# A change to a kernel

A Trainium2 kernel in raw Bass. Each change is traced through the code before it is run; then its result is given, and at the end why.

## The inputs

The reference program's inputs, by name, type and shape:

~~~text
x: float32 [4, 512, 256]
ctx_1024: float32 [4, 512, 256]
L0_attn_norm_w: float32 [2, 256]
L0_attn_in_proj_w: float32 [2, 1024, 256]
L0_attn_conv_w: float32 [2, 512, 4]
L0_attn_conv_b: float32 [2, 512]
L0_attn_x_proj_w: float32 [2, 48, 512]
L0_attn_dt_w: float32 [2, 512, 16]
L0_attn_dt_b: float32 [2, 512]
L0_attn_A_log: float32 [2, 512, 16]
L0_attn_Dp: float32 [2, 512]
L0_attn_out_w: float32 [2, 256, 512]
L0_xattn_Wq: float32 [256, 256]
L0_xattn_bq: float32 [256]
L0_xattn_Wk: float32 [256, 256]
L0_xattn_bk: float32 [256]
L0_xattn_Wv: float32 [256, 256]
L0_xattn_bv: float32 [256]
L0_xattn_Wo: float32 [256, 256]
L0_xattn_bo: float32 [256]
L0_ffn_Wg: float32 [256, 8]
L0_ffn_Wu: float32 [8, 256, 512]
L0_ffn_Wd: float32 [8, 512, 256]
L0_ffn_W1: float32 [256, 512]
L0_ffn_W2: float32 [512, 256]
~~~

## The kernel

This version passes the check below. Parts that the changes do not touch are left out, as marked.

~~~python
from contextlib import ExitStack
import numpy as np
import concourse.bass as bass
from concourse import mybir
ALU = mybir.AluOpType
ACT = mybir.ActivationFunctionType
AX = mybir.AxisListType
F32 = mybir.dt.float32
U32 = mybir.dt.uint32
P = 128
BETA = 0.6
EPS = 1e-5
NSTATE = 16
NTAP = 4
QC = P - NSTATE
HEADS, HDIM = 16, 16
HROW = 32
EXPERTS = 8
SP_MAX = 40.0
class Sem:
    def __init__(self, nc, ctx, name):
        self.handle = ctx.enter_context(nc.semaphore(name))
        self.count = 0
class Queue:
    def __init__(self, nc, ctx, name, engine):
        self.engine, self.waited = engine, {}
        self.sem = Sem(nc, ctx, "done_" + name)
    def wait(self, *marks):
        for m in marks:
            if m is None or self.waited.get(m[0], 0) >= m[1]:
                continue
            self.waited[m[0]] = m[1]
            self.engine.wait_ge(m[0].handle, m[1])
    def do(self, f):
        f(self.engine)
    def mark(self, f):
        self.sem.count += 1
        f(self.engine).then_inc(self.sem.handle, 1)
        return (self.sem, self.sem.count)
    def load(self, sem, f):
        sem.count += 16
        f(self.engine).then_inc(sem.handle, 16)
        return (sem, sem.count)
    def last(self):
        return (self.sem, self.sem.count) if self.sem.count else None
def build(nc, d, out, upto=3):
    B, S, D = d["x"].shape
    T = B * S
    NT, TB_, KD = T // P, S // P, D // P
    L = 2
    DI = d["conv_w"].shape[1]
    ET = DI // P
    RANK = 16
    NCH = -(-S // QC)
    CH = [min(QC, S - c * QC) for c in range(NCH)]
    WPAD = NCH * QC + NSTATE
    GN = 4
    F = d["W1"].shape[1]
    FT = F // P
    with ExitStack() as ctx:
# ... lines 61 to 63 left out
        ALLQ = (pe, dve, act, pool, sp)
        def sb(c, name, shape, dt=F32):
            return c.enter_context(nc.sbuf_tensor(name, shape, dt))
        def sem(name):
            return Sem(nc, ctx, name)
        def load(name, dst, src, *after):
            sp.wait(*after)
            return sp.load(sem("ld_" + name), lambda e: e.dma_start(dst, src))
        def phase_border():
            marks = [q.last() for q in ALLQ]
            for q in ALLQ:
                q.wait(*marks)
        psum = ctx.enter_context(nc.psum_tensor("psum", [P, 8, 512], F32))
        ident = sb(ctx, "ident", [P, P])
        xm = sb(ctx, "xm", [P, NT, D])
        stat = sb(ctx, "stat", [P, NT, 12])
# ... lines 80 to 103 left out
        with ExitStack() as mc:
            w_in = sb(mc, "w_in", [P, L, KD, 2 * DI])
            w_xp = sb(mc, "w_xp", [P, L, ET, RANK + 2 * NSTATE])
            w_dt = sb(mc, "w_dt", [RANK, L, DI])
            w_out = sb(mc, "w_out", [P, L, ET, D])
            w_cv = sb(mc, "w_cv", [P, L, ET, NTAP])
            vecs = sb(mc, "vecs", [P, L, 3, ET])
            normw = sb(mc, "normw", [P, L, KD])
            alog = sb(mc, "alog", [P, L, ET, NSTATE])
            aneg = sb(mc, "aneg", [P, L, ET, NSTATE])
            toep = sb(mc, "toep", [P, QC])
            keep = sb(mc, "keep", [P, 1])
            carry_id = sb(mc, "carry_id", [P, NCH, NSTATE])
            xs = sb(mc, "xs", [P, TB_, D])
            xnT = sb(mc, "xnT", [P, KD, S])
            xraw = sb(mc, "xraw", [P, ET, NTAP - 1 + S])
            uw = sb(mc, "uw", [P, ET, WPAD])
            xbs = sb(mc, "xbs", [P, 2, ET, WPAD])
            sz = sb(mc, "sz", [P, 2, ET, S])
            delta = sb(mc, "delta", [P, 2, ET, S])
            dlr = sb(mc, "dlr", [RANK, S])
            uT = sb(mc, "uT", [P, 2, NCH, DI])
            bcol = sb(mc, "bcol", [P, 2, NCH, NSTATE])
            bend = sb(mc, "bend", [P, NCH, NSTATE])
            ccol = sb(mc, "ccol", [P, 2, TB_, NSTATE])
            NG = NSTATE // GN
            filt = sb(mc, "filt", [P, 2, NCH, GN, QC])
            yacc = sb(mc, "yacc", [P, TB_, DI])
            NDA, NH = 3, 10
            dA = sb(mc, "dA", [P, NDA, S])
            hst = sb(mc, "hst", [P, NH, S])
            wt = {}
            for name, dst in (("normw", normw), ("w_in", w_in), ("w_cv", w_cv), ("vecs", vecs), ("w_xp", w_xp),
# ... lines 137 to 139 left out
            m_zero = [pool.mark(lambda e: e.memset(xraw[:], 0.0)), pool.mark(lambda e: e.memset(uw[:], 0.0)),
                      pool.mark(lambda e: e.memset(xbs[:], 0.0))]
            act.wait(wt["alog"])
            m = act.mark(lambda e: e.activation(aneg[:], alog[:], ACT.Exp))
            dve.wait(m)
            m_aneg = dve.mark(lambda e: e.tensor_scalar(aneg[:], aneg[:], -1.0, None, ALU.mult))
            v_free, t_free, x_free = [None] * 3, [None] * 3, [None] * 2
            cnt = {"v": 0, "t": 0, "x": 0}
            def bank(kind, base, free):
                i = cnt[kind] % len(free)
                cnt[kind] += 1
                pe.wait(free[i])
                return i, psum[:, base + i, :]
            def xbank():
                return bank("x", 6, x_free)
            def transpose4(dst, srcs):
                for j, s in enumerate(srcs):
                    f = lambda e, j=j, s=s: e.transpose(dst[:, j * P:(j + 1) * P], s, ident[:])
                    if j < len(srcs) - 1:
                        pe.do(f)
                return pe.mark(f)
# ... lines 161 to 167 left out
            def front(k):
# ... lines 169 to 174 left out
                for t in range(TB_):
                    m = act.mark(lambda e, t=t: e.activation(xs[:, t, :], xm[:, t0 + t, :], ACT.Square,
                                                             accum_out=stat[:, t0 + t, 10:11]))
# ... lines 178 to 180 left out
                dve.wait(m)
                m = dve.mark(lambda e: e.reciprocal(stat[:, t0:t0 + TB_, 9], stat[:, t0:t0 + TB_, 8]))
                dve.wait(m)
                for t in range(TB_):
                    m = dve.mark(lambda e, t=t: e.tensor_scalar(xs[:, t, :], xm[:, t0 + t, :], stat[:, t0 + t, 9:10],
                                                                None, ALU.mult))
                pe.wait(m)
                yield
                for kt in range(KD):
                    i, bk = xbank()
                    m = transpose4(bk, [xs[:, t, kt * P:(kt + 1) * P] for t in range(TB_)])
                    me["xs_read"] = m
                    dve.wait(m, prev.get("xnT_read"), wt["normw"])
                    x_free[i] = dve.mark(lambda e, kt=kt, bk=bk: e.tensor_scalar(xnT[:, kt, :], bk, normw[:, l, kt:kt + 1],
                                                                                 None, ALU.mult))
                yield
                pe.wait(x_free[i], wt["w_in"])
                act.wait(*m_zero, prev.get("xraw_read"), old.get("sz_read"))
                dve.wait(wt["w_cv"], prev.get("uw_read"), *m_zero)
                conv = []
                for m8 in range(2 * ET):
                    i, bk = xbank()
                    for kt in range(KD):
                        f = lambda e, kt=kt, bk=bk, m8=m8: e.matmul(bk, w_in[:, l, kt, m8 * P:(m8 + 1) * P], xnT[:, kt, :],
                                                                    start=kt == 0, stop=kt == KD - 1)
                        m = pe.mark(f) if kt == KD - 1 else pe.do(f)
                    act.wait(m)
                    if m8 < ET:
                        x_free[i] = act.mark(lambda e, bk=bk, m8=m8: e.copy(xraw[:, m8, NTAP - 1:], bk))
                        dve.wait(x_free[i])
                        dst = uw[:, m8, NSTATE:NSTATE + S]
                        m = dve.mark(lambda e, m8=m8, dst=dst: e.tensor_scalar(dst, xraw[:, m8, 0:S], w_cv[:, l, m8, 0:1], None, ALU.mult))
                        for tap in range(1, NTAP):
                            dve.wait(m)
                            m = dve.mark(lambda e, m8=m8, dst=dst, tap=tap: e.scalar_tensor_tensor(
                                out=dst, in0=xraw[:, m8, tap:tap + S], scalar=w_cv[:, l, m8, tap:tap + 1], in1=dst,
                                op0=ALU.mult, op1=ALU.add))
                        conv.append(m)
                    else:
                        x_free[i] = act.mark(lambda e, bk=bk, m8=m8: e.activation(sz[:, par, m8 - ET, :], bk, ACT.Silu))
                    if m8 % 2:
                        yield
                me["xnT_read"] = m_z = pe.last()
                me["sz"] = act.last()
                act.wait(old.get("xbs_read"), wt["vecs"])
                for m4 in range(ET):
                    act.wait(conv[m4])
                    m = act.mark(lambda e, m4=m4: e.activation(xbs[:, par, m4, NSTATE:NSTATE + S], uw[:, m4, NSTATE:NSTATE + S],
                                                               ACT.Silu, bias=vecs[:, l, 0, m4:m4 + 1]))
                me["xbs"] = m
                pe.wait(m, wt["w_xp"])
                yield
                i, bk = xbank()
                for kt in range(ET):
                    f = lambda e, kt=kt, bk=bk: e.matmul(bk[0:RANK, :], w_xp[:, l, kt, 0:RANK], xbs[:, par, kt, NSTATE:NSTATE + S],
                                                         start=kt == 0, stop=kt == ET - 1)
                    m = pe.mark(f) if kt == ET - 1 else pe.do(f)
                act.wait(m, prev.get("dlr_read"))
                x_free[i] = m_dlr = act.mark(lambda e, bk=bk: e.copy(dlr[:], bk[0:RANK, :]))
                i, bk = xbank()
                for c in range(NCH):
                    for kt in range(ET):
                        f = lambda e, c=c, kt=kt, bk=bk: e.matmul(
                            bk[:, c * NSTATE:(c + 1) * NSTATE], xbs[:, par, kt, c * QC:c * QC + P],
                            w_xp[:, l, kt, RANK:RANK + NSTATE], start=kt == 0, stop=kt == ET - 1)
                        pe.do(f)
                for t in range(TB_):
                    for kt in range(ET):
                        f = lambda e, t=t, kt=kt, bk=bk: e.matmul(
                            bk[:, (NCH + t) * NSTATE:(NCH + t + 1) * NSTATE],
                            xbs[:, par, kt, NSTATE + t * P:NSTATE + (t + 1) * P],
                            w_xp[:, l, kt, RANK + NSTATE:], start=kt == 0, stop=kt == ET - 1)
                        m = pe.mark(f) if (t, kt) == (TB_ - 1, ET - 1) else pe.do(f)
                dve.wait(m, wt["keep"], wt["carry_id"], old.get("bcol_read"), old.get("ccol_read"))
                m = dve.mark(lambda e, bk=bk: e.scalar_tensor_tensor(
                    out=bcol[:, par].rearrange("p c n -> p (c n)"), in0=bk[:, 0:NCH * NSTATE], scalar=keep[:, 0:1],
                    in1=carry_id[:].rearrange("p c n -> p (c n)"), op0=ALU.mult, op1=ALU.add))
                me["bcol"] = m
                x_free[i] = me["ccol"] = dve.mark(lambda e, bk=bk: e.tensor_copy(
                    ccol[:, par].rearrange("p c n -> p (c n)"), bk[:, NCH * NSTATE:(NCH + TB_) * NSTATE]))
                dve.wait(m, wt["toep"], prev.get("bend_read"))
                m_bend = dve.mark(lambda e: e.tensor_scalar(bend[:], bcol[:, par], toep[:, QC - 1:QC], None, ALU.mult))
                yield
                pe.wait(m_dlr, wt["w_dt"])
                dve.wait(wt["vecs"], me["xnT_read"], old.get("delta_read"))
                for m4 in range(ET):
                    i, bk = xbank()
                    m = pe.mark(lambda e, m4=m4, bk=bk: e.matmul(bk, w_dt[:, l, m4 * P:(m4 + 1) * P], dlr[:], start=True, stop=True))
                    dve.wait(m)
                    m = dve.mark(lambda e, m4=m4, bk=bk: e.tensor_scalar(delta[:, par, m4, :], bk, vecs[:, l, 1, m4:m4 + 1], None, ALU.add))
                    x_free[i] = m
                    dve.wait(m, conv[-1])
                    m = dve.mark(lambda e, m4=m4: e.tensor_scalar(xraw[:, m4, NTAP - 1:], delta[:, par, m4, :], SP_MAX, None, ALU.min))
                me["dlr_read"] = pe.last()
                yield
                act.wait(m)
                m = act.mark(lambda e: e.activation(xraw[:, :, NTAP - 1:], xraw[:, :, NTAP - 1:], ACT.Exp))
                act.wait(m)
                m = act.mark(lambda e: e.activation(xraw[:, :, NTAP - 1:], xraw[:, :, NTAP - 1:], ACT.Ln, bias=1.0))
                dve.wait(m)
                yield
                m = dve.mark(lambda e: e.tensor_tensor(delta[:, par], delta[:, par], xraw[:, :, NTAP - 1:], ALU.max))
                me["delta"] = me["xraw_read"] = m
                pool.wait(m, me["xbs"], *m_zero)
                m = pool.mark(lambda e: e.tensor_tensor(uw[:, :, NSTATE:NSTATE + S], delta[:, par],
                                                        xbs[:, par, :, NSTATE:NSTATE + S], ALU.mult))
                pe.wait(m)
                act.wait(old.get("uT_read"))
                yield
                for c in range(NCH):
                    i, bk = xbank()
                    m = transpose4(bk, [uw[:, et, c * QC:c * QC + P] for et in range(ET)])
                    act.wait(m)
                    x_free[i] = act.mark(lambda e, c=c, bk=bk: e.copy(uT[:, par, c, :], bk))
                    if c % 2:
                        yield
                me["uw_read"] = pe.last()
                pe.wait(m_bend)
                for c in range(NCH - 1):
                    i, bk = xbank()
                    pe.wait(x_free[i], act.last())
                    m = pe.mark(lambda e, c=c, bk=bk: e.matmul(bk[0:NSTATE, :], bend[:, c, :], uT[:, par, c, :], start=True, stop=True))
                    act.wait(m, act.last())
                    x_free[i] = act.mark(lambda e, c=c, bk=bk: e.copy(uT[0:NSTATE, par, c + 1, :], bk[0:NSTATE, :]))
                    yield
                me["bend_read"] = pe.last()
                me["uT"] = act.last()
            g_state = {"n": 0}
            filt_free = [None, None]
            def build_filter(k, g):
                slot = g_state["n"] % 2
                g_state["n"] += 1
                pool.wait(done[k]["bcol"], wt["toep"], filt_free[slot])
                par = k % 2
                m = pool.mark(lambda e: e.tensor_tensor(
                    filt[:, slot], toep[:, :].unsqueeze(1).unsqueeze(1).to_broadcast([P, NCH, GN, QC]),
                    bcol[:, par, :, g * GN:(g + 1) * GN].unsqueeze(3).to_broadcast([P, NCH, GN, QC]), ALU.mult))
                done[k]["bcol_read"] = m
                return slot, m
            dA_free, h_free = [None] * NDA, [None] * NH
            y_free = [None]
            ready_filter = {}
            def main(k, side):
# ... lines 324 to 326 left out
                ym = [None] * TB_
                pend = None
                pe.wait(me["uT"])
                act.wait(me["delta"], m_aneg)
                dve.wait(me["ccol"])
                def add_state(n, hs, t):
                    i, bk = bank("t", 3, t_free)
                    pe.wait(hs[-1][1])
                    m = transpose4(bk, [hst[:, s, t * P:(t + 1) * P] for s, _ in hs])
                    dve.wait(m, ym[t], y_free[0] if n == 0 else None)
                    c = ccol[:, par, t, n:n + 1]
                    if n == 0:
                        f = lambda e: e.tensor_scalar(yacc[:, t, :], bk, c, None, ALU.mult)
                    else:
                        f = lambda e: e.scalar_tensor_tensor(out=yacc[:, t, :], in0=bk, scalar=c, in1=yacc[:, t, :],
                                                             op0=ALU.mult, op1=ALU.add)
                    ym[t] = t_free[i] = dve.mark(f)
                    if t == TB_ - 1:
                        for s, _ in hs:
                            h_free[s] = pe.last()
                for n in range(NSTATE):
                    g = n // GN
                    if (k, g) not in ready_filter:
                        ready_filter[k, g] = build_filter(k, g)
# ... lines 351 to 353 left out
                    hs = []
                    for et in range(ET):
                        i, bk = bank("v", 0, v_free)
                        pe.wait(m_f)
                        for c in range(NCH):
                            f = lambda e, c=c, et=et, bk=bk, slot=slot, n=n: e.matmul(
                                bk[:, c * QC:c * QC + CH[c]], uT[:, par, c, et * P:(et + 1) * P],
                                filt[:, slot, c, n % GN, 0:CH[c]], start=True, stop=True)
                            m_v = pe.mark(f) if c == NCH - 1 else pe.do(f)
                        a = cnt["a"] = cnt.get("a", -1) + 1
                        a %= NDA
                        act.wait(dA_free[a])
                        m_a = act.mark(lambda e, a=a, et=et, n=n: e.activation(dA[:, a, :], delta[:, par, et, :], ACT.Exp,
                                                                               scale=aneg[:, l, et, n:n + 1]))
                        s = cnt["h"] = cnt.get("h", -1) + 1
                        s %= NH
                        dve.wait(m_v, m_a, h_free[s])
                        m_h = dve.mark(lambda e, a=a, s=s, bk=bk: e.tensor_tensor_scan(hst[:, s, :], dA[:, a, :], bk, 0.0,
                                                                                       ALU.mult, ALU.add))
# ... lines 373 to 376 left out
                    if n % GN == GN - 1:
                        filt_free[slot] = pe.last()
                    pend = (n, hs)
                    if side is not None:
                        next(side, None)
                me["uT_read"], me["delta_read"] = pe.last(), act.last()
                for t in range(TB_):
                    add_state(*pend, t)
                me["ccol_read"] = dve.last()
                for s in side or ():
                    pass
                if k + 1 < n_items:
                    ready_filter[k + 1, 0] = build_filter(k + 1, 0)
                pe.wait(*ym)
                for et in range(ET):
                    i, bk = xbank()
                    m = transpose4(bk, [yacc[:, t, et * P:(et + 1) * P] for t in range(TB_)])
                    dve.wait(m, me["xbs"])
                    xd = xbs[:, par, et, NSTATE:NSTATE + S]
                    x_free[i] = m = dve.mark(lambda e, et=et, bk=bk, xd=xd: e.scalar_tensor_tensor(
                        out=xd, in0=xd, scalar=vecs[:, l, 2, et:et + 1], in1=bk, op0=ALU.mult, op1=ALU.add))
                    pool.wait(m, me["sz"])
                    m_g = pool.mark(lambda e, et=et, xd=xd: e.tensor_tensor(sz[:, par, et, :], sz[:, par, et, :], xd, ALU.mult))
                y_free[0] = pe.last()
                me["xbs_read"] = m_g
                pe.wait(m_g, wt["w_out"])
                for t in range(TB_):
                    i, bk = xbank()
                    for kt in range(ET):
                        f = lambda e, t=t, kt=kt, bk=bk: e.matmul(bk[:, 0:D], sz[:, par, kt, t * P:(t + 1) * P], w_out[:, l, kt, :],
                                                                  start=kt == 0, stop=kt == ET - 1)
                        m = pe.mark(f) if kt == ET - 1 else pe.do(f)
                    dve.wait(m)
                    x_free[i] = dve.mark(lambda e, t=t, bk=bk: e.tensor_tensor(xm[:, b * TB_ + t, :], xm[:, b * TB_ + t, :], bk[:, 0:D], ALU.add))
                me["sz_read"] = pe.last()
                stream[b] = dve.last()
            for _ in front(0):
                pass
            for k in range(n_items):
                main(k, front(k + 1) if k + 1 < n_items else None)
# ... lines 417 to 423 left out
        if upto >= 2:
            with ExitStack() as ac:
                HG = HEADS // 4
# ... lines 427 to 496 left out
                    def pair():
                        i = pc["n"] % 3
                        pc["n"] += 1
                        pe.wait(pair_free[i])
                        return i
# ... lines 502 to 526 left out
                        def values(kv, hp, p, m_e):
                            pe.wait(m_e)
                            for j in range(2):
                                h = 2 * hp + j
                                f = lambda e, j=j, h=h: e.matmul(
                                    psum[h * HROW:(h + 1) * HROW, 6, :], vt[:, kv, (hg * 4 + h) * HROW:(hg * 4 + h + 1) * HROW],
                                    pT[:, p, j, :], start=kv == 0, stop=kv == TB_ - 1, tile_position=(0, h * HROW))
                                m = pe.mark(f) if j else pe.do(f)
                            pT_free[p] = m
# ... lines 536 to 584 left out
        if upto >= 3:
            with ExitStack() as fc:
# ... lines 587 to 602 left out
                for b in range(B):
# ... lines 604 to 623 left out
                    G = gate[:, lo:hi, :]
# ... lines 625 to 707 left out
def shape_constants():
# ... lines 709 to 713 left out
    keep = (np.arange(P) >= NSTATE).astype(f)[:, None]
    n_chunks = -(-512 // QC)
    carry_id = np.zeros((P, n_chunks, NSTATE), f)
# ... lines 717 to 720 left out
    return {"toep": toep.astype(f), "keep": keep, "carry_id": carry_id, "spread": spread,
            "ident": np.eye(P, dtype=f), "iota": np.tile(np.arange(EXPERTS, dtype=f), (P, 1))}
# ... lines 723 to 725 left out
    def tiles(a):
        *lead, k, n = a.shape
        return c(np.moveaxis(a.reshape(*lead, k // P, P, n), -2, 0))
    def cols(a):
        return c(a.reshape(a.shape[0], -1, P, a.shape[2]).transpose(2, 0, 1, 3))
    def strips(w):
        k = w.shape[0]
        o = np.zeros((k, HEADS, HROW), f)
        o[:, :, :HDIM] = w.reshape(k, HEADS, HDIM)
        return o.reshape(k, HEADS * HROW)
    d = dict(shape_constants())
    d["x"] = c(i["x"])
    d["w_in"] = tiles(i["L0_attn_in_proj_w"].transpose(0, 2, 1))
    d["w_xp"] = tiles(i["L0_attn_x_proj_w"].transpose(0, 2, 1))
    d["w_dt"] = c(i["L0_attn_dt_w"].transpose(2, 0, 1))
    d["w_out"] = tiles(i["L0_attn_out_w"].transpose(0, 2, 1))
# ... lines 742 to 753 left out
    bq, bk, bv = (strips(i["L0_xattn_" + n][None])[0] for n in ("bq", "bk", "bv"))
# ... lines 755 to 765 left out
UPTO = 3
def kernel(**inputs):
    import concourse.bacc as _bacc
    from concourse import mybir as _mybir
    from concourse.bass_utils import run_bass_kernel_spmd as _run
    nc = _bacc.Bacc("TRN2", target_bir_lowering=False, num_devices=1)
    arrays = layouts({k: np.asarray(v) for k, v in inputs.items()})
    aps = {k: nc.dram_tensor(k + "_dram", a.shape, _mybir.dt.from_np(a.dtype), kind="ExternalInput").ap() for k, a in arrays.items()}
    out = nc.dram_tensor("out_dram", arrays["x"].shape, _mybir.dt.float32, kind="ExternalOutput").ap()
    build(nc, aps, out, UPTO)
    r = _run(nc, [{k + "_dram": a for k, a in arrays.items()}], core_ids=[0])
    return r.results[0]["out_dram"]
~~~

## The check

Each version is built for the chip and then run in the instruction-level simulator with its race detector on. The run must end, and the outputs must be finite and agree with the reference within bounds. A version can fail by a data race, a semaphore race, a deadlock, NaN or inf, wrong values, a read of memory that it has not written, or a refusal by the build. The simulator fills memory that was never written with NaN and refuses most reads of bytes that still belong to an earlier tile. The race detector takes semaphore waits and drains, with what follows from them, as order. Queue order serves between TensorE's matmuls and transposes, except in the row-tile case below; on another engine it does not order a compute instruction's write after an earlier compute instruction's read, whatever the distance. It also counts as data races, when nothing orders them, two engines on one PSUM bank and 32-partition quadrant, reads included; two matmuls from different row tiles of one tiling mode into one bank and quadrant; and two Pool instructions in which different Q7 cores both read or both write the same 16 partitions, the cores being counted from each operand's start partition. A wait on an engine's compute instruction covers its earlier compute instructions. Most reads of SBUF or PSUM bytes last written under another tensor's name are refused, padding included.

## Change 1, to the kernel above

~~~diff
--- before.py
+++ after.py
@@ -121,30 +121,33 @@
             xbs = sb(mc, "xbs", [P, 2, ET, WPAD])
             sz = sb(mc, "sz", [P, 2, ET, S])
             delta = sb(mc, "delta", [P, 2, ET, S])
-            dlr = sb(mc, "dlr", [RANK, S])
+            RBC = RANK + 2 * NSTATE
+            dbc = sb(mc, "dbc", [RBC, WPAD])
             uT = sb(mc, "uT", [P, 2, NCH, DI])
             bcol = sb(mc, "bcol", [P, 2, NCH, NSTATE])
             bend = sb(mc, "bend", [P, NCH, NSTATE])
             ccol = sb(mc, "ccol", [P, 2, TB_, NSTATE])
             NG = NSTATE // GN
             filt = sb(mc, "filt", [P, 2, NCH, GN, QC])
-            yacc = sb(mc, "yacc", [P, TB_, DI])
-            NDA, NH = 3, 10
+            yacc = sb(mc, "yacc", [P, 2, TB_, DI])
+            NDA, NH = 3, 9
             dA = sb(mc, "dA", [P, NDA, S])
             hst = sb(mc, "hst", [P, NH, S])
             wt = {}
-            for name, dst in (("normw", normw), ("w_in", w_in), ("w_cv", w_cv), ("vecs", vecs), ("w_xp", w_xp),
+            wt["w_in", 0] = load("w_in0", w_in[:, 0], d["w_in"][:, 0])
+            for name, dst in (("normw", normw), ("w_cv", w_cv), ("vecs", vecs), ("w_xp", w_xp),
                               ("w_dt", w_dt), ("alog", alog), ("toep", toep), ("keep", keep), ("carry_id", carry_id),
                               ("w_out", w_out)):
                 wt[name] = load(name, dst[:], d[name])
+            wt["w_in", 1] = load("w_in1", w_in[:, 1], d["w_in"][:, 1])
             m_zero = [pool.mark(lambda e: e.memset(xraw[:], 0.0)), pool.mark(lambda e: e.memset(uw[:], 0.0)),
-                      pool.mark(lambda e: e.memset(xbs[:], 0.0))]
+                      pool.mark(lambda e: e.memset(xbs[:], 0.0)), pool.mark(lambda e: e.memset(dbc[:], 0.0))]
             act.wait(wt["alog"])
             m = act.mark(lambda e: e.activation(aneg[:], alog[:], ACT.Exp))
             dve.wait(m)
             m_aneg = dve.mark(lambda e: e.tensor_scalar(aneg[:], aneg[:], -1.0, None, ALU.mult))
             v_free, t_free, x_free = [None] * 3, [None] * 3, [None] * 2
-            cnt = {"v": 0, "t": 0, "x": 0}
+            cnt = {"v": 0, "t": 0, "x": 0, "a": 0, "h": 0}
             def bank(kind, base, free):
                 i = cnt[kind] % len(free)
                 cnt[kind] += 1
@@ -173,138 +176,139 @@
                 t0 = b * TB_
                 act.wait(stream[b], prev.get("xs_read"), m_eps)
                 for t in range(TB_):
-                    m = act.mark(lambda e, t=t: e.activation(xs[:, t, :], xm[:, t0 + t, :], ACT.Square,
-                                                             accum_out=stat[:, t0 + t, 10:11]))
+                    m = act.mark(lambda e: e.activation(xs[:, t, :], xm[:, t0 + t, :], ACT.Square,
+                                                        accum_out=stat[:, t0 + t, 10:11]))
                 act.wait(m)
                 m = act.mark(lambda e: e.activation(stat[:, t0:t0 + TB_, 8], stat[:, t0:t0 + TB_, 10], ACT.Sqrt,
                                                     scale=1.0 / D, bias=epst[:, 0:1]))
+                yield
+                yield
+                yield
                 dve.wait(m)
                 m = dve.mark(lambda e: e.reciprocal(stat[:, t0:t0 + TB_, 9], stat[:, t0:t0 + TB_, 8]))
                 dve.wait(m)
                 for t in range(TB_):
-                    m = dve.mark(lambda e, t=t: e.tensor_scalar(xs[:, t, :], xm[:, t0 + t, :], stat[:, t0 + t, 9:10],
-                                                                None, ALU.mult))
+                    m = dve.mark(lambda e: e.tensor_scalar(xs[:, t, :], xm[:, t0 + t, :], stat[:, t0 + t, 9:10],
+                                                           None, ALU.mult))
+                yield
                 pe.wait(m)
-                yield
                 for kt in range(KD):
                     i, bk = xbank()
-                    m = transpose4(bk, [xs[:, t, kt * P:(kt + 1) * P] for t in range(TB_)])
-                    me["xs_read"] = m
+                    me["xs_read"] = m = transpose4(bk, [xs[:, t, kt * P:(kt + 1) * P] for t in range(TB_)])
+                    yield
                     dve.wait(m, prev.get("xnT_read"), wt["normw"])
-                    x_free[i] = dve.mark(lambda e, kt=kt, bk=bk: e.tensor_scalar(xnT[:, kt, :], bk, normw[:, l, kt:kt + 1],
-                                                                                 None, ALU.mult))
-                yield
-                pe.wait(x_free[i], wt["w_in"])
-                act.wait(*m_zero, prev.get("xraw_read"), old.get("sz_read"))
-                dve.wait(wt["w_cv"], prev.get("uw_read"), *m_zero)
+                    x_free[i] = m_xn = dve.mark(lambda e: e.tensor_scalar(xnT[:, kt, :], bk, normw[:, l, kt:kt + 1],
+                                                                          None, ALU.mult))
+                yield
+                def project(m8):
+                    i, bk = xbank()
+                    pe.wait(m_xn, wt["w_in", l])
+                    for kt in range(KD):
+                        f = lambda e: e.matmul(bk, w_in[:, l, kt, m8 * P:(m8 + 1) * P], xnT[:, kt, :],
+                                               start=kt == 0, stop=kt == KD - 1)
+                        m = pe.mark(f) if kt == KD - 1 else pe.do(f)
+                    return i, bk, m
                 conv = []
-                for m8 in range(2 * ET):
-                    i, bk = xbank()
-                    for kt in range(KD):
-                        f = lambda e, kt=kt, bk=bk, m8=m8: e.matmul(bk, w_in[:, l, kt, m8 * P:(m8 + 1) * P], xnT[:, kt, :],
-                                                                    start=kt == 0, stop=kt == KD - 1)
-                        m = pe.mark(f) if kt == KD - 1 else pe.do(f)
-                    act.wait(m)
-                    if m8 < ET:
-                        x_free[i] = act.mark(lambda e, bk=bk, m8=m8: e.copy(xraw[:, m8, NTAP - 1:], bk))
-                        dve.wait(x_free[i])
-                        dst = uw[:, m8, NSTATE:NSTATE + S]
-                        m = dve.mark(lambda e, m8=m8, dst=dst: e.tensor_scalar(dst, xraw[:, m8, 0:S], w_cv[:, l, m8, 0:1], None, ALU.mult))
-                        for tap in range(1, NTAP):
-                            dve.wait(m)
-                            m = dve.mark(lambda e, m8=m8, dst=dst, tap=tap: e.scalar_tensor_tensor(
-                                out=dst, in0=xraw[:, m8, tap:tap + S], scalar=w_cv[:, l, m8, tap:tap + 1], in1=dst,
-                                op0=ALU.mult, op1=ALU.add))
-                        conv.append(m)
-                    else:
-                        x_free[i] = act.mark(lambda e, bk=bk, m8=m8: e.activation(sz[:, par, m8 - ET, :], bk, ACT.Silu))
-                    if m8 % 2:
-                        yield
-                me["xnT_read"] = m_z = pe.last()
-                me["sz"] = act.last()
-                act.wait(old.get("xbs_read"), wt["vecs"])
+                for m8 in range(ET):
+                    i, bk, m = project(m8)
+                    yield
+                    act.wait(m, *m_zero, prev.get("xraw_read"), prev.get("uw_read"), wt["w_cv"])
+                    m_raw = act.mark(lambda e: e.copy(xraw[:, m8, NTAP - 1:], bk))
+                    dst = uw[:, m8, NSTATE:NSTATE + S]
+                    x_free[i] = m = act.mark(lambda e: e.activation(dst, bk, ACT.Identity, scale=w_cv[:, l, m8, NTAP - 1:NTAP]))
+                    yield
+                    for tap in range(NTAP - 1):
+                        dve.wait(m)
+                        m = dve.mark(lambda e: e.scalar_tensor_tensor(
+                            out=dst, in0=xraw[:, m8, tap:tap + S], scalar=w_cv[:, l, m8, tap:tap + 1], in1=dst,
+                            op0=ALU.mult, op1=ALU.add))
+                    conv.append(m)
+                act.wait(old.get("sz_read"), old.get("xbs_read"), wt["vecs"])
                 for m4 in range(ET):
-                    act.wait(conv[m4])
-                    m = act.mark(lambda e, m4=m4: e.activation(xbs[:, par, m4, NSTATE:NSTATE + S], uw[:, m4, NSTATE:NSTATE + S],
-                                                               ACT.Silu, bias=vecs[:, l, 0, m4:m4 + 1]))
-                me["xbs"] = m
+                    i, bk, m = project(ET + m4)
+                    yield
+                    act.wait(m, conv[m4])
+                    x_free[i] = act.mark(lambda e: e.activation(sz[:, par, m4, :], bk, ACT.Silu))
+                    m = act.mark(lambda e: e.activation(xbs[:, par, m4, NSTATE:NSTATE + S], uw[:, m4, NSTATE:NSTATE + S],
+                                                        ACT.Silu, bias=vecs[:, l, 0, m4:m4 + 1]))
+                me["xnT_read"] = pe.last()
+                me["sz"] = me["xbs"] = m
+                yield
+                i, bk = xbank()
                 pe.wait(m, wt["w_xp"])
+                for kt in range(ET):
+                    f = lambda e: e.matmul(bk[0:RBC, :], w_xp[:, l, kt, :], xbs[:, par, kt, NSTATE:NSTATE + S],
+                                           start=kt == 0, stop=kt == ET - 1)
+                    m = pe.mark(f) if kt == ET - 1 else pe.do(f)
+                yield
+                act.wait(m, prev.get("dbc_read"))
+                x_free[i] = m_dbc = act.mark(lambda e: e.copy(dbc[:, NSTATE:NSTATE + S], bk[0:RBC, :]))
                 yield
                 i, bk = xbank()
-                for kt in range(ET):
-                    f = lambda e, kt=kt, bk=bk: e.matmul(bk[0:RANK, :], w_xp[:, l, kt, 0:RANK], xbs[:, par, kt, NSTATE:NSTATE + S],
-                                                         start=kt == 0, stop=kt == ET - 1)
-                    m = pe.mark(f) if kt == ET - 1 else pe.do(f)
-                act.wait(m, prev.get("dlr_read"))
-                x_free[i] = m_dlr = act.mark(lambda e, bk=bk: e.copy(dlr[:], bk[0:RANK, :]))
-                i, bk = xbank()
-                for c in range(NCH):
-                    for kt in range(ET):
-                        f = lambda e, c=c, kt=kt, bk=bk: e.matmul(
-                            bk[:, c * NSTATE:(c + 1) * NSTATE], xbs[:, par, kt, c * QC:c * QC + P],
-                            w_xp[:, l, kt, RANK:RANK + NSTATE], start=kt == 0, stop=kt == ET - 1)
-                        pe.do(f)
-                for t in range(TB_):
-                    for kt in range(ET):
-                        f = lambda e, t=t, kt=kt, bk=bk: e.matmul(
-                            bk[:, (NCH + t) * NSTATE:(NCH + t + 1) * NSTATE],
-                            xbs[:, par, kt, NSTATE + t * P:NSTATE + (t + 1) * P],
-                            w_xp[:, l, kt, RANK + NSTATE:], start=kt == 0, stop=kt == ET - 1)
-                        m = pe.mark(f) if (t, kt) == (TB_ - 1, ET - 1) else pe.do(f)
+                pe.wait(m_dbc)
+                starts = [c * QC for c in range(NCH)] + [NSTATE + t * P for t in range(TB_)]
+                for j, w0 in enumerate(starts):
+                    f = lambda e: e.transpose(bk[:, j * RBC:(j + 1) * RBC], dbc[:, w0:w0 + P], ident[0:RBC, 0:RBC])
+                    m = pe.mark(f) if j == len(starts) - 1 else pe.do(f)
+                yield
                 dve.wait(m, wt["keep"], wt["carry_id"], old.get("bcol_read"), old.get("ccol_read"))
-                m = dve.mark(lambda e, bk=bk: e.scalar_tensor_tensor(
-                    out=bcol[:, par].rearrange("p c n -> p (c n)"), in0=bk[:, 0:NCH * NSTATE], scalar=keep[:, 0:1],
-                    in1=carry_id[:].rearrange("p c n -> p (c n)"), op0=ALU.mult, op1=ALU.add))
+                tv = bk[:, 0:len(starts) * RBC].rearrange("p (j r) -> p j r", r=RBC)
+                m = dve.mark(lambda e: e.scalar_tensor_tensor(
+                    out=bcol[:, par], in0=tv[:, 0:NCH, RANK:RANK + NSTATE], scalar=keep[:, 0:1], in1=carry_id[:],
+                    op0=ALU.mult, op1=ALU.add))
                 me["bcol"] = m
-                x_free[i] = me["ccol"] = dve.mark(lambda e, bk=bk: e.tensor_copy(
-                    ccol[:, par].rearrange("p c n -> p (c n)"), bk[:, NCH * NSTATE:(NCH + TB_) * NSTATE]))
+                x_free[i] = me["ccol"] = dve.mark(lambda e: e.tensor_copy(ccol[:, par], tv[:, NCH:, RANK + NSTATE:]))
                 dve.wait(m, wt["toep"], prev.get("bend_read"))
                 m_bend = dve.mark(lambda e: e.tensor_scalar(bend[:], bcol[:, par], toep[:, QC - 1:QC], None, ALU.mult))
-                yield
-                pe.wait(m_dlr, wt["w_dt"])
-                dve.wait(wt["vecs"], me["xnT_read"], old.get("delta_read"))
                 for m4 in range(ET):
                     i, bk = xbank()
-                    m = pe.mark(lambda e, m4=m4, bk=bk: e.matmul(bk, w_dt[:, l, m4 * P:(m4 + 1) * P], dlr[:], start=True, stop=True))
-                    dve.wait(m)
-                    m = dve.mark(lambda e, m4=m4, bk=bk: e.tensor_scalar(delta[:, par, m4, :], bk, vecs[:, l, 1, m4:m4 + 1], None, ALU.add))
-                    x_free[i] = m
-                    dve.wait(m, conv[-1])
-                    m = dve.mark(lambda e, m4=m4: e.tensor_scalar(xraw[:, m4, NTAP - 1:], delta[:, par, m4, :], SP_MAX, None, ALU.min))
-                me["dlr_read"] = pe.last()
-                yield
-                act.wait(m)
-                m = act.mark(lambda e: e.activation(xraw[:, :, NTAP - 1:], xraw[:, :, NTAP - 1:], ACT.Exp))
-                act.wait(m)
-                m = act.mark(lambda e: e.activation(xraw[:, :, NTAP - 1:], xraw[:, :, NTAP - 1:], ACT.Ln, bias=1.0))
+                    pe.wait(m_dbc, wt["w_dt"])
+                    m = pe.mark(lambda e: e.matmul(bk, w_dt[:, l, m4 * P:(m4 + 1) * P], dbc[0:RANK, NSTATE:NSTATE + S], start=True, stop=True))
+                    yield
+                    act.wait(m, old.get("delta_read"), conv[-1])
+                    x_free[i] = m = act.mark(lambda e: e.activation(delta[:, par, m4, :], bk, ACT.Identity, bias=vecs[:, l, 1, m4:m4 + 1]))
+                me["dbc_read"] = pe.last()
+                yield
                 dve.wait(m)
-                yield
-                m = dve.mark(lambda e: e.tensor_tensor(delta[:, par], delta[:, par], xraw[:, :, NTAP - 1:], ALU.max))
+                m = dve.mark(lambda e: e.tensor_scalar(xraw[:, :, NTAP - 1:], delta[:, par], SP_MAX, None, ALU.min))
+                yield
+                for part in range(2):
+                    act.wait(m)
+                    xr2 = xraw[:, 2 * part:2 * part + 2, NTAP - 1:]
+                    m2 = act.mark(lambda e: e.activation(xr2, xr2, ACT.Exp))
+                    act.wait(m2)
+                    m2 = act.mark(lambda e: e.activation(xr2, xr2, ACT.Ln, bias=1.0))
+                    yield
+                yield
+                yield
+                for m4 in range(ET):
+                    dve.wait(m2)
+                    m = dve.mark(lambda e: e.tensor_tensor(delta[:, par, m4, :], delta[:, par, m4, :], xraw[:, m4, NTAP - 1:], ALU.max))
+                    pool.wait(m, me["xbs"], *m_zero)
+                    m_u = pool.mark(lambda e: e.tensor_tensor(uw[:, m4, NSTATE:NSTATE + S], delta[:, par, m4, :],
+                                                              xbs[:, par, m4, NSTATE:NSTATE + S], ALU.mult))
+                    yield
                 me["delta"] = me["xraw_read"] = m
-                pool.wait(m, me["xbs"], *m_zero)
-                m = pool.mark(lambda e: e.tensor_tensor(uw[:, :, NSTATE:NSTATE + S], delta[:, par],
-                                                        xbs[:, par, :, NSTATE:NSTATE + S], ALU.mult))
-                pe.wait(m)
-                act.wait(old.get("uT_read"))
+                ready_filter[k, 0] = build_filter(k, 0)
                 yield
                 for c in range(NCH):
                     i, bk = xbank()
+                    pe.wait(m_u)
                     m = transpose4(bk, [uw[:, et, c * QC:c * QC + P] for et in range(ET)])
-                    act.wait(m)
-                    x_free[i] = act.mark(lambda e, c=c, bk=bk: e.copy(uT[:, par, c, :], bk))
-                    if c % 2:
-                        yield
+                    yield
+                    act.wait(m, old.get("uT_read"))
+                    x_free[i] = m_uT = act.mark(lambda e: e.copy(uT[:, par, c, :], bk))
                 me["uw_read"] = pe.last()
-                pe.wait(m_bend)
                 for c in range(NCH - 1):
+                    yield
                     i, bk = xbank()
-                    pe.wait(x_free[i], act.last())
-                    m = pe.mark(lambda e, c=c, bk=bk: e.matmul(bk[0:NSTATE, :], bend[:, c, :], uT[:, par, c, :], start=True, stop=True))
-                    act.wait(m, act.last())
-                    x_free[i] = act.mark(lambda e, c=c, bk=bk: e.copy(uT[0:NSTATE, par, c + 1, :], bk[0:NSTATE, :]))
-                    yield
+                    pe.wait(m_bend, m_uT)
+                    m = pe.mark(lambda e: e.matmul(bk[0:NSTATE, :], bend[:, c, :], uT[:, par, c, :], start=True, stop=True))
+                    yield
+                    act.wait(m, m_uT)
+                    x_free[i] = m_uT = act.mark(lambda e: e.copy(uT[0:NSTATE, par, c + 1, :], bk[0:NSTATE, :]))
                 me["bend_read"] = pe.last()
-                me["uT"] = act.last()
+                me["uT"] = m_uT
             g_state = {"n": 0}
             filt_free = [None, None]
             def build_filter(k, g):
@@ -318,102 +322,112 @@
                 done[k]["bcol_read"] = m
                 return slot, m
             dA_free, h_free = [None] * NDA, [None] * NH
-            y_free = [None]
+            y_free = [None, None]
             ready_filter = {}
-            def main(k, side):
+            def add_state(k, n, hs, t):
+                par, me = k % 2, done[k]
+                i, bk = bank("t", 3, t_free)
+                pe.wait(hs[-1][1])
+                m = transpose4(bk, [hst[:, s, t * P:(t + 1) * P] for s, _ in hs])
+                c = ccol[:, par, t, n:n + 1]
+                if n == 0:
+                    dve.wait(m, y_free[par], me["ccol"])
+                    f = lambda e: e.tensor_scalar(yacc[:, par, t, :], bk, c, None, ALU.mult)
+                else:
+                    dve.wait(m, me["y", t])
+                    f = lambda e: e.scalar_tensor_tensor(out=yacc[:, par, t, :], in0=bk, scalar=c, in1=yacc[:, par, t, :],
+                                                         op0=ALU.mult, op1=ALU.add)
+                me["y", t] = t_free[i] = dve.mark(f)
+                if t == TB_ - 1:
+                    for s, _ in hs:
+                        h_free[s] = pe.last()
+                    if n == NSTATE - 1:
+                        me["ccol_read"] = t_free[i]
+            def main(k, pend, side):
                 l, b = items[k]
                 par = k % 2
                 me = done[k]
-                ym = [None] * TB_
-                pend = None
-                pe.wait(me["uT"])
-                act.wait(me["delta"], m_aneg)
-                dve.wait(me["ccol"])
-                def add_state(n, hs, t):
-                    i, bk = bank("t", 3, t_free)
-                    pe.wait(hs[-1][1])
-                    m = transpose4(bk, [hst[:, s, t * P:(t + 1) * P] for s, _ in hs])
-                    dve.wait(m, ym[t], y_free[0] if n == 0 else None)
-                    c = ccol[:, par, t, n:n + 1]
-                    if n == 0:
-                        f = lambda e: e.tensor_scalar(yacc[:, t, :], bk, c, None, ALU.mult)
-                    else:
-                        f = lambda e: e.scalar_tensor_tensor(out=yacc[:, t, :], in0=bk, scalar=c, in1=yacc[:, t, :],
-                                                             op0=ALU.mult, op1=ALU.add)
-                    ym[t] = t_free[i] = dve.mark(f)
-                    if t == TB_ - 1:
-                        for s, _ in hs:
-                            h_free[s] = pe.last()
                 for n in range(NSTATE):
                     g = n // GN
-                    if (k, g) not in ready_filter:
-                        ready_filter[k, g] = build_filter(k, g)
                     slot, m_f = ready_filter[k, g]
                     if n % GN == 0 and g + 1 < NG:
                         ready_filter[k, g + 1] = build_filter(k, g + 1)
                     hs = []
                     for et in range(ET):
                         i, bk = bank("v", 0, v_free)
-                        pe.wait(m_f)
+                        pe.wait(m_f, me["uT"])
                         for c in range(NCH):
-                            f = lambda e, c=c, et=et, bk=bk, slot=slot, n=n: e.matmul(
-                                bk[:, c * QC:c * QC + CH[c]], uT[:, par, c, et * P:(et + 1) * P],
-                                filt[:, slot, c, n % GN, 0:CH[c]], start=True, stop=True)
+                            f = lambda e: e.matmul(bk[:, c * QC:c * QC + CH[c]], uT[:, par, c, et * P:(et + 1) * P],
+                                                   filt[:, slot, c, n % GN, 0:CH[c]], start=True, stop=True)
                             m_v = pe.mark(f) if c == NCH - 1 else pe.do(f)
-                        a = cnt["a"] = cnt.get("a", -1) + 1
-                        a %= NDA
-                        act.wait(dA_free[a])
-                        m_a = act.mark(lambda e, a=a, et=et, n=n: e.activation(dA[:, a, :], delta[:, par, et, :], ACT.Exp,
-                                                                               scale=aneg[:, l, et, n:n + 1]))
-                        s = cnt["h"] = cnt.get("h", -1) + 1
-                        s %= NH
+                        a = cnt["a"] % NDA
+                        cnt["a"] += 1
+                        act.wait(dA_free[a], me["delta"], m_aneg)
+                        m_a = act.mark(lambda e: e.activation(dA[:, a, :], delta[:, par, et, :], ACT.Exp,
+                                                              scale=aneg[:, l, et, n:n + 1]))
+                        s = cnt["h"] % NH
+                        cnt["h"] += 1
                         dve.wait(m_v, m_a, h_free[s])
-                        m_h = dve.mark(lambda e, a=a, s=s, bk=bk: e.tensor_tensor_scan(hst[:, s, :], dA[:, a, :], bk, 0.0,
-                                                                                       ALU.mult, ALU.add))
+                        m_h = dve.mark(lambda e: e.tensor_tensor_scan(hst[:, s, :], dA[:, a, :], bk, 0.0, ALU.mult, ALU.add))
                         v_free[i] = dA_free[a] = m_h
                         hs.append((s, m_h))
                         if pend is not None:
                             add_state(*pend, et)
+                        next(side, None)
                     if n % GN == GN - 1:
                         filt_free[slot] = pe.last()
-                    pend = (n, hs)
-                    if side is not None:
-                        next(side, None)
+                    pend = (k, n, hs)
                 me["uT_read"], me["delta_read"] = pe.last(), act.last()
-                for t in range(TB_):
-                    add_state(*pend, t)
-                me["ccol_read"] = dve.last()
-                for s in side or ():
+                for _ in side:
                     pass
-                if k + 1 < n_items:
-                    ready_filter[k + 1, 0] = build_filter(k + 1, 0)
-                pe.wait(*ym)
+                return pend
+            def back(k):
+                l, b = items[k]
+                par = k % 2
+                me = done[k]
                 for et in range(ET):
                     i, bk = xbank()
-                    m = transpose4(bk, [yacc[:, t, et * P:(et + 1) * P] for t in range(TB_)])
+                    pe.wait(*[me["y", t] for t in range(TB_)])
+                    m = transpose4(bk, [yacc[:, par, t, et * P:(et + 1) * P] for t in range(TB_)])
+                    yield
                     dve.wait(m, me["xbs"])
                     xd = xbs[:, par, et, NSTATE:NSTATE + S]
-                    x_free[i] = m = dve.mark(lambda e, et=et, bk=bk, xd=xd: e.scalar_tensor_tensor(
+                    x_free[i] = m = dve.mark(lambda e: e.scalar_tensor_tensor(
                         out=xd, in0=xd, scalar=vecs[:, l, 2, et:et + 1], in1=bk, op0=ALU.mult, op1=ALU.add))
                     pool.wait(m, me["sz"])
-                    m_g = pool.mark(lambda e, et=et, xd=xd: e.tensor_tensor(sz[:, par, et, :], sz[:, par, et, :], xd, ALU.mult))
-                y_free[0] = pe.last()
+                    m_g = pool.mark(lambda e: e.tensor_tensor(sz[:, par, et, :], sz[:, par, et, :], xd, ALU.mult))
+                y_free[par] = pe.last()
                 me["xbs_read"] = m_g
-                pe.wait(m_g, wt["w_out"])
+                yield
+                yield
                 for t in range(TB_):
                     i, bk = xbank()
+                    pe.wait(m_g, wt["w_out"])
                     for kt in range(ET):
-                        f = lambda e, t=t, kt=kt, bk=bk: e.matmul(bk[:, 0:D], sz[:, par, kt, t * P:(t + 1) * P], w_out[:, l, kt, :],
-                                                                  start=kt == 0, stop=kt == ET - 1)
+                        f = lambda e: e.matmul(bk[:, 0:D], sz[:, par, kt, t * P:(t + 1) * P], w_out[:, l, kt, :],
+                                               start=kt == 0, stop=kt == ET - 1)
                         m = pe.mark(f) if kt == ET - 1 else pe.do(f)
-                    dve.wait(m)
-                    x_free[i] = dve.mark(lambda e, t=t, bk=bk: e.tensor_tensor(xm[:, b * TB_ + t, :], xm[:, b * TB_ + t, :], bk[:, 0:D], ALU.add))
+                    yield
+                    dve.wait(m)
+                    x_free[i] = dve.mark(lambda e: e.tensor_tensor(xm[:, b * TB_ + t, :], xm[:, b * TB_ + t, :], bk[:, 0:D], ALU.add))
                 me["sz_read"] = pe.last()
                 stream[b] = dve.last()
+            def sides(k):
+                for _ in range(ET):
+                    yield
+                if k:
+                    yield from back(k - 1)
+                if k + 1 < n_items:
+                    yield from front(k + 1)
             for _ in front(0):
                 pass
+            pend = None
             for k in range(n_items):
-                main(k, front(k + 1) if k + 1 < n_items else None)
+                pend = main(k, pend, sides(k))
+            for t in range(TB_):
+                add_state(*pend, t)
+            for _ in back(n_items - 1):
+                pass
         phase_border()
         xres = sb(ctx, "xres", [P, NT, D])
         m_x1 = []
~~~

### Trace

1. Hunks in order.
 - Allocation: `dlr` becomes `dbc` [48, WPAD], `yacc` gains a parity axis, and `NH` goes from 10 to 9. `w_in` loads in two halves with keys `("w_in", 0)` and `("w_in", 1)`. A memset of `dbc` is added, and `cnt` gets "a" and "h".
 - `front`: many more yields and fewer, wider matmuls. B and C now come from nine transposes of `dbc`. ScalarE does the last conv tap and the delta bias. `build_filter(k, 0)` moves inside `front`.
 - `main`: `add_state` moves out, and `pend` crosses items. `next(side, None)` now runs once per `et`.
 - `back` and `sides` are new generators.

2. Shapes. `add_state(*pend, et)` uses `et` as the t index, `xr2 = xraw[:, 2 * part:2 * part + 2, ...]` covers four tiles in two parts, and the constants use 512. So S=512 and TB_=ET=4, NCH=ceil(512/112)=5, WPAD=576. `bk[:, 0:D]` limits D to 512, so KD is at most 4; 256 is likely, which gives KD=2.

3. Does the space still fit? `yacc` grows 8192 bytes, `dbc` is 256 above `dlr`, and `hst` shrinks 2048, a net +6400 bytes per partition. Lines 80 to 103 are left out, so the total cannot be formed. Left there.

4. Do the lambdas without default arguments bind late to wrong values? `do` and `mark` call `f(self.engine)` at once, before any yield or loop step. Closed by `f(self.engine).then_inc(...)`.

5. Is the `w_in` split covered? `project` has `pe.wait(m_xn, wt["w_in", l])`, and each half has its own semaphore through `load`. Covered.

6. Conv. ScalarE copies the bank to `xraw`, then writes tap 3 into `uw` by `Identity` with a [P,1] scale. `dve.wait(m)` on the later mark covers the earlier copy too. The three zero columns come from `m_zero`, which ScalarE waits for before `m`, so VectorE inherits it. `x_free[i]` is the later of the two bank reads. Sound.

7. The `dbc` route. The matmul output has 48 rows, and the copy goes to columns 16 to 527. Columns 0 to 15 and 528 to 575 hold the memset. ScalarE has waited `*m_zero`, whose fourth entry is now that memset, and `pe.wait(m_dbc)` follows. Nine transposes of 48 columns fill 432 of 512 in one bank. `tv` is read with one PSUM tensor input and the other operand in SBUF, so it is legal. `dbc_read` is the last PE mark and guards the next copy.

8. `hst` with 9 slots: scan number 4n+et reuses the slot of scan 4n+et-9. For et=0 that is group n-3; for et=1 to 3 it is group n-2. Group n-2 gets `h_free` at t=3 during n-1, et=3, which is emitted earlier. No stale free mark here.

9. x banks 6 and 7 with yields between: in `project`, `back` and the rest, the consumer that sets `x_free[i]` is emitted before the next `xbank()` but one. `sides` runs `back` fully before `front`, so only one generator uses the banks at a time. Fine.

10. Filter slots. `slot = g_state["n"] % 2`, and the build waits `filt_free[slot]` as it stands at emission. For item 0: g0 takes slot 0 in `front(0)`; g1 takes slot 1 at n=0; g2 takes slot 0 at n=4; g3 takes slot 1 at n=8. The fifth build, item 1's g0, takes slot 0. Slot 0 is read by item 0's g2 for n=8 to 11, and `filt_free[slot] = pe.last()` for it is set at the end of n=11. Before the change the fifth build came after the whole loop. Question: is it now emitted after n=11?

11. Count the resumptions. `next(side, None)` has index 4n+et, and filt_free for g2 is set after index 47. So the build needs index 48 or later. For k=0, `sides` spends indices 0 to 3 on its own yields, `if k:` skips `back`, and `front(1)` starts at index 4.
 Yields in `front` before `ready_filter[k, 0] = build_filter(k, 0)`:
 - 3 after Sqrt;
 - 1 after the scaling (4);
 - KD=2 (6), then 1 (7);
 - the conv loop's two per tile (15);
 - the gate loop's four (19), then 1 (20);
 - after the x_proj matmul (21), after the copy (22), after the transposes (23);
 - four delta matmuls (27), then 1 (28);
 - after the min (29), two parts (31), two bare yields (33);
 - four in the max loop (37).
 The build is emitted at index 4+37=41: n=10, et=1. With KD=4 it would be 43, still n=10. Part of the head of `front` is left out, but the printed lines show no further yields there, and seven more would be needed to reach 48.

12. What holds that Pool instruction? `pool.wait(done[k]["bcol"], wt["toep"], filt_free[slot])`. At index 41, `filt_free[0]` is the mark from the end of n=3, g0's last read. Earlier Pool work waits for item 1's delta, for its own inputs and, in item 0's builds of g2 and g3, for the `filt_free` marks from the ends of n=3 and n=7. None of these refers to matmuls emitted later.

13. The other side. After index 41 the PE queue still gets n=10, et=2 and 3, and n=11, et=0 to 3. Each reads `filt[:, slot, c, n % GN, 0:CH[c]]` with slot 0. Their wait is `pe.wait(m_f, me["uT"])`, where `m_f` is g2's old build, already passed. The new build writes the whole of `filt[:, 0]`. The PE does later wait on Pool for `front` and for item 1's g0, but that does not order these reads before the write. The matmuls of n=8, 9 and the start of n=10 are likewise unordered with it unless a chain through h or v happens to cover them. The Trainium overview states that engines run in parallel and synchronize only through semaphores, so nothing closes this.

14. For k of 1 and more, `back` adds 4+2+4=10 yields, so the build lands at index 51, n=12, after the mark is set. Only the first item is exposed, but `front(1)` runs whenever there are two items, and L=2 gives at least that.

15. `yacc` by parity: `y_free[par]` is set by `back(k-2)`, emitted in main(k-1). The first `add_state` of item k comes in main(k) at n=1. In order.

16. Weighing: the slot-0 overwrite in item 0 is unordered against the PE reads on every schedule. It would also yield wrong values for states 10 and 11, but the race detector meets it first. The unformed space total is a small remaining risk. Forecast: a data race on `filt` slot 0 between Pool's build for item 1 and the matmuls of item 0's group 2.

Verdict before the run: it fails with a data race (chance of passing: 4 in 100).

### Result

The version failed with a data race.

~~~text
RaceCondition: Single-core race (core 0)
WRITE(filt) without proper synchronization with prior op READ(filt) which is PE instruction #469, but this WRITE is only synchronized with PE instructions through #459.
Prior Instruction I-1264 :  PE Matmult out=[dt.float32@psum_set:[[4096, 128], [1, 112]]] in=[dt.float32@filt_set+224:[[4480, 128], [1, 112]], dt.float32@uT_set+256:[[5120, 128], [1, 128]]] start_tensor_calc=True stop_tensor_calc=True tile_size=(128, 128) tile_position=(0, 0) 
Current Instruction I-1263 :  PL TensorTensor out=[dt.float32@filt_set:[[4480, 128], [1, 2240]]] in=[dt.float32@toep_set:[[112, 128], [0, 5], [0, 4], [1, 112]], dt.float32@bcol_set+80:[[160, 128], [16, 5], [1, 4], [0, 112]]] op=AluOpType.mult  update:S[done_gpsimd]++1
~~~

## Trying a fix

Step 11 found this fault. `bcol_set+80` is item 1's parity; `filt_set+224` with `uT_set+256` is item 0's n=10, et=2, the matmul emitted just after the index 41 build. Its read, PE #469, lies beyond the #459 that Pool's write I-1263 knows.

~~~diff
--- before.py
+++ after.py
@@ -290,5 +290,6 @@
                     yield
                 me["delta"] = me["xraw_read"] = m
-                ready_filter[k, 0] = build_filter(k, 0)
+                if k == 0:
+                    ready_filter[k, 0] = build_filter(k, 0)
                 yield
                 for c in range(NCH):
@@ -381,4 +382,6 @@
                 for _ in side:
                     pass
+                if k + 1 < n_items:
+                    ready_filter[k + 1, 0] = build_filter(k + 1, 0)
                 return pend
             def back(k):
~~~

Item k+1's first build now follows all sixteen states of item k, so `filt_free[0]` holds group 2's last read, and the drained side has set `bcol`. Builds keep their alternating slots, and every wait names a mark emitted earlier, so no deadlock arises. No memory is added. The remaining risk is a second race in the widely rearranged `front` or `back` that the stop at item 0 hid; the printed free marks there were found in order. Chance of passing: 87 in 100.

The patched version passed the check.

The pass confirms the late build position: the simulator reports no other fault, though the patched version was not run on a chip. The patch cures the fault. It gives up emitting the next item's first filter build inside the interleaved `front`, before the state loop of `main` ends, also for later items, whose build at index 51 was already safe. The start of n=12 would also do, once `bcol` is recorded. No run tested either hunk alone.

## Why change 1 failed

The deciding rule is in the code: `build_filter` takes `filt_free[slot]` as it stands at emission, so its wait covers only marks already recorded. In the passing kernel the build stood after the whole n loop, when the n=11 mark existed. The Trainium overview says engines synchronize only through semaphores, so on a chip item 0's matmuls could read item 1's filter (not run).

The trace in hindsight. Steps 10 to 13 decided it, and they hold. The reported read is the first PE use after resumption 41, which fits KD=2 and a left-out head of `front` without yields, both assumed in step 11 (the position alone fixes only their sum).

Step 13 left open whether n=8, 9 and the start of n=10 were covered. The message puts order through #459, and counting back five filter matmuls and four transposes for et=1 puts that at the end of n=10, et=0, so only et=1 onwards is exposed. The wrong values of step 16 were not observed, since the run stopped at the race. The space doubt of step 3 is settled: the version built.

To carry over. When a buffer build moves into an interleaved generator and its wait reads a Python-side free mark, count resumptions to see whether the last reader's mark has been recorded when the build is emitted, or whether another wait orders that read before the build.
